# A change to a kernel

A Trainium2 kernel in raw Bass for eight cores. Each change is traced through the code before it is run; then its result is given, and at the end why.

## The inputs

From the reference program:

~~~python
kernel_name = 'mk_early_fusion_d1_tok_img256_r4_07d63d'
~~~

The reference program's inputs, by name, type and shape, before any split over the cores:

~~~text
x: float32 [8, 1, 1024, 64]
txt: float32 [8, 512, 64]
L0_tok_d_gamma_batched: float32 [1024, 1024]
L0_tok_Wq: float32 [64, 64]
L0_tok_bq: float32 [64]
L0_tok_Wk: float32 [64, 64]
L0_tok_bk: float32 [64]
L0_tok_Wv: float32 [64, 64]
L0_tok_bv: float32 [64]
L0_tok_Wo: float32 [64, 64]
L0_tok_bo: float32 [64]
L0_tok_prelu_a: float32 []
L0_attn_fw_norm: float32 [64]
L0_attn_fw_in_proj: float32 [256, 64]
L0_attn_fw_conv_w: float32 [128, 4]
L0_attn_fw_conv_b: float32 [128]
L0_attn_fw_x_proj: float32 [36, 128]
L0_attn_fw_dt_w: float32 [128, 4]
L0_attn_fw_dt_b: float32 [128]
L0_attn_fw_A_log: float32 [128, 16]
L0_attn_fw_D: float32 [128]
L0_attn_fw_out_proj: float32 [64, 128]
L0_attn_bw_norm: float32 [64]
L0_attn_bw_in_proj: float32 [256, 64]
L0_attn_bw_conv_w: float32 [128, 4]
L0_attn_bw_conv_b: float32 [128]
L0_attn_bw_x_proj: float32 [36, 128]
L0_attn_bw_dt_w: float32 [128, 4]
L0_attn_bw_dt_b: float32 [128]
L0_attn_bw_A_log: float32 [128, 16]
L0_attn_bw_D: float32 [128]
L0_attn_bw_out_proj: float32 [64, 128]
L0_ffn_attention_mask: float32 [8, 1, 1, 1024]
L0_ffn_wr: float32 [64, 1]
L0_ffn_br: float32 [1]
L0_ffn_w1: float32 [64, 256]
L0_ffn_b1: float32 [256]
L0_ffn_w2: float32 [256, 64]
L0_ffn_b2: float32 [64]
~~~

## The kernel

This version passes the check below. Parts that the changes do not touch are left out, as marked.

~~~python
from contextlib import ExitStack
import concourse.bass as bass
import concourse.mybir as mybir
from concourse.alu_op_type import AluOpType as ALU
F32 = mybir.dt.float32
BF16 = mybir.dt.bfloat16
ACT = mybir.ActivationFunctionType
AX_X = mybir.AxisListType.X
NCORES = 8
P = 128
DM = 64
TI, TX = 1024, 512
L = TI + TX
NT, NI = L // P, TI // P
DI = 128
NS = 16
RK = 4
CH = 512
NC = L // CH
TC = CH // P
HID = 4 * DM
KK = L // 2 - 1
EPS = 1e-5
TAPS = 4
UNITS = [(1, 2), (0, 0), (0, 1), (1, 1), (0, 2), (1, 0)]
NU = len(UNITS)
NORM_ORDER = [2, 0, 1]
FINAL_ORDER = [1, 2, 0]
HID_BANKS = [(0, 1), (2, 4), (0, 1)]
TPC, NSTRIP, PAIRS = 16, 4, 8
# ... lines 31 to 40 left out
    return sum(n for _, n in pack)
def at_least(eng, sem, value):
    if value > 0:
        eng.wait_ge(sem, value)
def build(nc, T, out):
    with ExitStack() as ctx:
        def sb(name, shape, dt=F32):
            return ctx.enter_context(nc.sbuf_tensor(name, shape, dt))
        def sem(name):
            return ctx.enter_context(nc.semaphore(name))
        psum = ctx.enter_context(nc.psum_tensor("psum", [P, 8, 512], F32))
        bank = [psum[:, i, :] for i in range(8)]
        W = {}
        packs = {}
        for pname, pack, _ in PACKS:
# ... lines 56 to 60 left out
        ident = W["ident"]
# ... lines 62 to 68 left out
        resid = sb("resid", [P, NT, DM])
# ... lines 70 to 79 left out
        xl_t = front[:, 4 * 2 * CH:4 * 2 * CH + L]
        gamma = sb("gamma", [P, 2, NI, CH])
# ... lines 82 to 94 stand in the diff
        delta = sb("delta", [P, 2, CH])
        soft = sb("soft", [P, CH])
# ... lines 97 to 99 left out
        c_all = sb("c_all", [P, 2, CH])
# ... lines 101 to 105 left out
        y_gate = sb("y_gate", [P, CH])
# ... lines 107 to 114 left out
        xl, sq3 = (b[:, :, :, :].rearrange("p c t d -> p (c t) d") for b in (x_mid, x_sq))
        x_sum, y_out = (b.rearrange("p (t d) -> p t d", t=NT) for b in
                        carve(x_rms[:, :, :, :, :].rearrange("p c t a d -> p (c t a d)"), *[NT * DM] * 2))
        stat3 = sb("stat3", [P, 12, NT])
        WT, Q, DOT = 4, 6, 8
# ... lines 120 to 124 left out
        x_in, txt_in = sem("x_in"), sem("text_in")
# ... lines 126 to 132 stand in the diff
        pick_done = sem("pick_filled")
        k_mm, k_copied, q_mm, q_copied = sem("k_multiplied"), sem("k_copied"), sem("q_multiplied"), sem("q_copied")
# ... lines 135 to 141 stand in the diff
        z_mm, z_copied, z_done = sem("gate_multiplied"), sem("gate_copied"), sem("gate_silu_done")
# ... lines 143 to 150 left out
        decay_done, drive_done = sem("decay_done"), sem("drive_done")
        u_in, u_driven = [[sem(f"{n}{i}") for i in range(2)] for n in ("u_spread", "pool_drive_done")]
        scanned, part_done, state_added = sem("scanned"), sem("c_product"), sem("state_added")
# ... lines 154 to 159 stand in the diff
        row_mm, row_copied = sem("weight_row_multiplied"), sem("weight_row_copied")
        hid_mm, hid_done = sem("hidden_multiplied"), sem("hidden_done")
        ffn_mm, y_t_done = sem("ffn_multiplied"), sem("ffn_out_copied")
        last_part = sem("last_c_product")
# ... lines 164 to 166 left out
        def tiles(c):
            return slice(TC * c, TC * (c + 1))
        def cols(c):
            return slice(CH * c, CH * (c + 1))
        def over(ap, n):
            t = ap.shape[1]
# ... lines 173 to 178 stand in the diff
            return (4, 7) if u < NU - 1 else (4,)
        def by_pool(J):
            return J % PAIRS in pool_pairs(J // PAIRS)
        def own(J):
            return sum(not by_pool(k) for k in range(J))
# ... lines 184 to 188 left out
        def unit_before(u):
# ... lines 190 to 195 stand in the diff
            other = c - 1 if d == 0 else c + 1
            return max(chunk_ready(x) for x in (c, other) if 0 <= x < NC)
        TURN_BANK = {2: 5, 0: 7, 1: 7}
        SCORE_BANK = [0, 2, 2, 4, 4, 4, 4, 4]
        FIRST_MIXED = 3
        MIXING = NI - FIRST_MIXED
# ... lines 202 to 209 stand in the diff
        def _(sp):
            sp.dma_start(front[0:FIRST_ROWS, 0:first_w], T["first"]).then_inc(x_in, 16)
            for i in range(8):
                hh, s = i // 4, 2 * (i % 4)
# ... lines 214 to 237 left out
        def _(pool):
# ... lines 239 to 255 left out
            def c_product(u, j):
# ... lines 257 to 259 left out
                if J >= PAIRS:
                    pool.wait_ge(state_added, 2 * (J - 3))
                if J == 0:
                    pool.wait_ge(sc_mixed, 4)
                if J == 4:
                    pool.wait_ge(ret_mm, 2 * NI)
# ... lines 266 to 292 stand in the diff
            pool.wait_ge(ssm_in, 16)
            g_.tensor_copy(pick[:, :, :], W["fold"].rearrange("p (m o) -> p m o", o=1).to_broadcast([P, 32, NS]))\
# ... lines 295 to 301 left out
            for u in range(NU):
                for j in range(PAIRS):
# ... lines 304 to 314 left out
                        drive_product(u, 0)
# ... lines 316 to 322 stand in the diff
            g_.tensor_tensor(y_out[:, 0:TC, :], y_out[:, 0:TC, :], x_sum[:, 0:TC, :], ALU.add).then_inc(out_ready, 1)
        @block.scalar
        def _(act):
            a = nc.scalar
            act.dma_start(resid[:, NI:NT, :], T["txt"].rearrange("p (t d) -> p t d", d=DM)).then_inc(txt_in, 16)
# ... lines 328 to 334 left out
            def queries(i):
                act.wait_ge(q_mm, i + 1)
                a.activation(q_ext[:, cols(i)], bank[i][:, :], ACT.Copy).then_inc(q_copied, 1)
            def values():
                act.wait_ge(v_mm, 1)
                a.activation(v_all[:, :, :], bank[4][:, :].rearrange("p (s d) -> p s d", s=NI), ACT.Copy).then_inc(v_copied, 1)
# ... lines 341 to 349 stand in the diff
            def normed(c):
                n = chunk_ready(c) - 1
                act.wait_ge(xn_turned, n + 1)
                a.activation(x_pair[0:DM, 3 + CH * c:3 + CH * (c + 1)], bank[TURN_BANK[c]][0:DM, :], ACT.Copy)
                a.activation(x_pair[DM:P, 2 + CH * c:2 + CH * (c + 1)], bank[TURN_BANK[c]][DM:P, :], ACT.Copy).then_inc(xn_copied, 1)
            def silu_x(u, source):
                d, c = UNITS[u]
                act.wait_ge(conv_mm, u + 1)
                a.activation(xc[:, d, cols(c)], source[:, :], ACT.Silu, bias=W["conv_b"][:, d:d + 1]).then_inc(silu_done, 1)
            def z_copy(u):
                d, c = UNITS[u]
                act.wait_ge(z_mm, u + 1)
                a.activation(sz[:, d, cols(c)], SIDE[:, :], ACT.Copy).then_inc(z_copied, 1)
            def silu_z(u):
                d, c = UNITS[u]
                act.wait_ge(z_copied, u + 1)
# ... lines 366 to 375 stand in the diff
            def raw(u):
                d, _ = UNITS[u]
                act.wait_ge(raw_mm, u + 1)
                at_least(act, delta_done, u)
                a.activation(soft[:, :], SIDE[:, :], ACT.Abs, bias=W["dt_b"][:, d:d + 1]).then_inc(abs_done, 1)
# ... lines 381 to 383 left out
            def softplus(u):
                act.wait_ge(abs_done, u + 1)
                a.activation(soft[:, :], soft[:, :], ACT.Exp, scale=-1.0).then_inc(sexp_done, 1)
                act.wait_ge(sexp_done, u + 1)
                a.activation(soft[:, :], soft[:, :], ACT.Ln, bias=1.0).then_inc(slog_done, 1)
            def b_copy(u):
                act.wait_ge(rep_mm, u + 1)
                at_least(act, drive_done, own(pair(u - 1, 0)))
                for slot in range(2):
                    at_least(act, u_driven[slot], u - 1)
                a.activation(b_all[:, u % 2, :], SIDE[:, :], ACT.Copy).then_inc(b_copied, 1)
# ... lines 395 to 398 left out
            def decays(J):
                u, j = divmod(J, PAIRS)
                d, _ = UNITS[u]
                for i in range(2):
                    act.wait_ge(dl_mm, 2 * J + i + 1)
                    o, n = bank[DL_BANK + 2 * (J % 2) + i], d * TPC + 2 * j + i
                    a.activation(o[:, :], o[:, :], ACT.Exp, scale=a_neg[:, n:n + 1]).then_inc(decay_done, 1)
# ... lines 406 to 421 left out
            b_copy(0)
            act.wait_ge(prep_v, 3)
# ... lines 424 to 433 stand in the diff
                act.wait_ge(ones_row, 1)
                for odd in range(2):
                    a.activation(xl_t[0:DM, cols(c)].rearrange("p (t o q) -> p t o q", o=2, q=P)[:, :, odd, :],
                                 SIDE[DM * odd:DM * (odd + 1), 0:2 * P].rearrange("p (t q) -> p t q", q=P),
                                 ACT.Copy).then_inc(xt_copied, 1)
            def weight_row(m):
                act.wait_ge(row_mm, m + 1)
                a.activation(w_row[:, cols(FINAL_ORDER[m])], bank[ROW_BANK[m]][:, :], ACT.Copy).then_inc(row_copied, 1)
            c_copy(0)
# ... lines 443 to 480 stand in the diff
                            raw(u + 1)
                        if j == 2 + late:
                            softplus(u + 1)
# ... lines 484 to 494 stand in the diff
                        turned(1)
            def hidden(m):
                for hg in range(2):
                    act.wait_ge(hid_mm, 2 * m + hg + 1)
                    a.activation(hid[:, hg, cols(FINAL_ORDER[m])], bank[HID_BANKS[m][hg]][:, :], ACT.Gelu_apprx_tanh,
                                 bias=W["b_1"][:, hg:hg + 1]).then_inc(hid_done, 1)
            def ffn_out(m):
                c = FINAL_ORDER[m]
                act.wait_ge(ffn_mm, m + 1)
                for odd in range(2):
                    rows = slice(DM * odd, DM * (odd + 1))
                    last = a.activation(y_t[rows, c * 256:(c + 1) * 256].rearrange("p (t q) -> p t q", q=P),
# ... lines 507 to 512 stand in the diff
            weight_row(2)
            turned(2)
# ... lines 515 to 520 left out
        def _(pe):
            t_ = nc.tensor
            def mm(o, lhsT, rhs, start=True, stop=True, **kw):
                return t_.matmul(o, lhsT, rhs, start=start, stop=stop, **kw)
# ... lines 525 to 537 left out
            def retain(p):
                hh, s = divmod(2 * p, NI)
                pe.wait_ge(sc_mixed, p + 1)
                if s == 0:
                    pe.wait_ge(silu_done, 1)
                    at_least(pe, ret_copied, hh)
                for i in range(2):
                    mm(Y_BANK[DM * i:DM * i + DM, :], v_all[:, s + i, :], mixed[:, 2 * (p % 2) + i, :],
                       start=s == 0, stop=s == NI - 2).then_inc(ret_mm, 1)
            def mixer_out(hh):
# ... lines 548 to 559 stand in the diff
                    pe.wait_ge(z_copied, 2)
                for q in range(TC):
                    last = t_.transpose(bank[TURN_BANK[c]][:, q * P:(q + 1) * P], x_rms[:, c, q, :, :].rearrange("p a d -> p (a d)"), ident)
                last.then_inc(xn_turned, 1)
            def conv_z(u):
                d, c = UNITS[u]
                at = CH * c + (2 if d == 0 else 3)
# ... lines 567 to 573 stand in the diff
                at_least(pe, added, u - 2)
                mm(SIDE[:, :], gate_w[:, d, :], x_pair[:, at:at + CH]).then_inc(z_mm, 1)
# ... lines 576 to 593 left out
            def b_rows(u):
                d, c = UNITS[u]
                pe.wait_ge(relu_done, u + 1)
                mm(SIDE[:, :], bc_w[:, d, 0, :], xc[:, d, cols(c)]).then_inc(rep_mm, 1)
            def c_rows(u):
# ... lines 599 to 604 stand in the diff
                if u < NU - 1:
                    pe.wait_ge(c_copied, min(u + 3, NU))
                    if u == NU - 2:
# ... lines 608 to 617 stand in the diff
            def spread(o, J, i, data, turned=0):
                k = 2 * (J % PAIRS) + i
# ... lines 620 to 623 left out
            def spread_delta(J, i):
                u = J // PAIRS
                pe.wait_ge(delta_done, u + 1)
                at_least(pe, scanned, 2 * (J - 2) + i + 1)
                if J < 2:
                    pe.wait_ge(sc_mixed, 1 + 2 * J)
                spread(bank[DL_BANK + 2 * (J % 2) + i], J, i, delta[:, u % 2, :]).then_inc(dl_mm, 1)
            def keep_clock(J):
                pe.wait_ge(scanned, 2 * (J - 2) + 1)
                pe.wait_ge(zeros_set, 1)
                mm(bank[DL_BANK + 2 * (J % 2)][:, :], zeros[:, 0:P], zeros[:, :])
# ... lines 635 to 652 left out
            def skip(u):
# ... lines 654 to 660 stand in the diff
                u, j = divmod(J, PAIRS)
                kk, s = (2 * j + i) // NSTRIP, strip(J, i)
                pe.wait_ge(part_done, J + 1)
                if J == NU * PAIRS - 1 and i == 1:
                    pe.wait_ge(last_part, 1)
# ... lines 666 to 698 left out
            for i in range(2):
                spread_du(0, i)
# ... lines 701 to 707 stand in the diff
                for q in range(2):
                    t = TC * c + 2 * q
# ... lines 710 to 716 stand in the diff
                    pe.wait_ge(added, NU - 1)
                if m == 2:
                    pe.wait_ge(gated, NU)
                for q in range(TC):
                    t = TC * FINAL_ORDER[m] + q
                    last = mm(bank[ROW_BANK[m]][:, q * P:(q + 1) * P], stat3[:, WT, t:t + 1].to_broadcast([P, P]), ident)
                last.then_inc(row_mm, 1)
            END = NU * PAIRS
            def spreads(J, K):
                for i in range(2):
                    spread_delta(J, i)
                    spread_du(K, i)
            def sums(J):
                for i in range(2):
                    add_state(J, i)
# ... lines 732 to 737 left out
            spreads(2, 2)
# ... lines 739 to 777 stand in the diff
# ... lines 778 to 793 left out
                if J % 2 == 0:
# ... lines 795 to 800 stand in the diff
                    if j == 1 + late:
# ... lines 802 to 841 left out
            def turn_out(m):
# ... lines 843 to 845 left out
                for t in range(TC * FINAL_ORDER[m], TC * (FINAL_ORDER[m] + 1), 2):
                    last = t_.transpose(bank[4 + t // 8][:, t % 8 * DM:(t % 8 + 2) * DM], y_t[:, t * DM:(t + 2) * DM], ident)
                last.then_inc(y_turned, 1)
            def ranks(k):
                j, lo, up = PIECES[k]
                pe.wait_ge(compared, k + 1)
                for t in range(lo, up):
# ... lines 853 to 858 stand in the diff
# ... lines 859 to 878 left out
        def _(dve):
# ... lines 880 to 887 left out
            def mix(p):
                hh, s = divmod(2 * p, NI)
                dve.wait_ge(sc_mm, 2 * p + 2)
                dve.wait_ge(gamma_in[p], 16)
# ... lines 892 to 909 stand in the diff
                    lambda: v.tensor_tensor(st(NW), st(NW), st(x), ALU.mult),
                    lambda: v.tensor_scalar(st(NW), st(NW), -0.5, 1.5, ALU.mult, ALU.add),
                    lambda: v.tensor_tensor(st(r), st(NW), st(R0), ALU.mult),
                ]
            def norm(c):
                n = chunk_ready(c) - 1
                x, xm, xn = resid[:, tiles(c), :], x_mid[:, c, :, :], x_sq[:, c, :, :]
                def st(k):
                    return stat[:, c, k, :]
                def both(k):
                    return stat[:, c, k:k + 2, :]
                twice = xm.rearrange("p t (o d) -> p t o d", o=1).to_broadcast([P, TC, 2, DM])
                factor = st(RSTD + 1).rearrange("p (t o q) -> p t o q", o=1, q=1).to_broadcast([P, TC, 2, DM])
                steps = [
# ... lines 924 to 931 left out
                    lambda: v.tensor_tensor(x_rms[:, c, :, :, :], twice, factor, ALU.mult),
# ... lines 933 to 949 stand in the diff
                dve.wait_ge(du_mm, 2 * own(J) + 2)
                if own_back(J, 3) is not None:
                    dve.wait_ge(scanned, 2 * own_back(J, 3) + 2)
                v.tensor_tensor(drive[:, own(J) % 3, :, :], psum[:, DU_BANK:DU_BANK + 2, :],
                                b_all[:, u % 2, :].rearrange("p (o t) -> p o t", o=1).to_broadcast([P, 2, CH]),
                                ALU.mult).then_inc(drive_done, 1)
# ... lines 956 to 959 left out
            def delta_x(u):
# ... lines 961 to 968 left out
                else:
                    v.tensor_tensor(du[:, u % 2, :], delta[:, u % 2, :], xc[:, d, cols(c)], ALU.mult).then_inc(du_done, 1)
            def scans(J, tiles=(0, 1)):
                u, j = divmod(J, PAIRS)
                d, c = UNITS[u]
# ... lines 974 to 982 stand in the diff
                    if by_pool(J):
                        slot = pool_pairs(u).index(j)
                        dve.wait_ge(u_driven[slot], u + 1)
# ... lines 986 to 990 left out
                    v.tensor_tensor_scan(o[:, way], bank[DL_BANK + 2 * (J % 2) + i][:, way], driven,
                                         0.0 if before is None else o[:, end:end + 1], ALU.mult, ALU.add).then_inc(scanned, 1)
            def gate(u):
                d, c = UNITS[u]
                dve.wait_ge(state_added, TPC * (u + 1))
                dve.wait_ge(skip_mm, u + 1)
# ... lines 997 to 1008 stand in the diff
            def taps(d):
# ... lines 1010 to 1015 left out
                v.tensor_scalar(gate_w[:, d, :], W["in_z"][:, d * DI:(d + 1) * DI], W["norm"][:, d:d + 1], None,
                                ALU.mult).then_inc(prep_v, 1)
# ... lines 1018 to 1020 left out
# ... lines 1021 to 1026 stand in the diff
            taps(0)
            for d in range(2):
                v.tensor_scalar(diag_w[:, d, :], ident, W["skip_d"][:, d:d + 1], None, ALU.mult).then_inc(prep_v, 1)
# ... lines 1030 to 1032 left out
            mix(2)
# ... lines 1034 to 1040 stand in the diff
                    lambda: v.tensor_reduce(st(S1), x, AX_X, ALU.add),
# ... lines 1042 to 1049 left out
                    lambda: v.tensor_tensor(st(WT), st(DOT), st(RSTD), ALU.mult),
# ... lines 1051 to 1069 stand in the diff
                    last = v.scalar_tensor_tensor(hi[:, j * P:(j + 1) * P], w_row[:, j * P:(j + 1) * P], w, W["before"],
                                                  ALU.is_le, ALU.mult, accum_out=row_sum[:, 0, j:j + 1])
                at = slice(max(lo, j + 1) * P, up * P)
                if at.start < at.stop:
                    slot = 1 if up == NT else 2
# ... lines 1075 to 1077 left out
            def last_c_product():
                J = NU * PAIRS - 1
                u, j = divmod(J, PAIRS)
                d, _ = UNITS[u]
# ... lines 1082 to 1130 stand in the diff
                if u == NU - 1 and j == 4:
# ... lines 1132 to 1134 left out
            last_c_product()
# ... lines 1136 to 1142 stand in the diff
                compare(k)
# ... lines 1144 to 1170 left out
    return np.ascontiguousarray(np.concatenate(parts, axis=1))
# ... lines 1172 to 1177 left out
    def both(n):
        return [np.asarray(I[f"L0_attn_{d}_{n}"]) for d in ("fw", "bw")]
    def side(arrays):
        return np.concatenate(arrays, axis=1)
    def down(*arrays):
        return np.concatenate(arrays, axis=0)
# ... lines 1184 to 1237 left out
~~~

## The check

Each version is built for the chip and then run in the instruction-level simulator with its race detector on. The run must end, and the outputs must be finite and agree with the reference within bounds. A version can fail by a data race, a semaphore race, a deadlock, NaN or inf, wrong values, a read of memory that it has not written, or a refusal by the build. The simulator fills memory that was never written with NaN and refuses most reads of bytes that still belong to an earlier tile.

## Change 1, to the kernel above

~~~diff
--- before.py
+++ after.py
@@ -82,13 +82,14 @@
         y_first = gamma[:, 0, :, :].rearrange("p (s i) t -> p s i t", i=2)
         v_all = sb("v_all", [P, NI, DM])
         r_t = sb("r_t", [P, 2, CH])
-        y_bias = sb("y_bias", [P, TC, DM])
-        y_neg = sb("y_neg", [P, TC, DM])
+        y_over = sb("y_over", [P, TC, DM])
+        y_under = sb("y_under", [P, TC, DM])
+        slope_neg = sb("slope_neg", [P, 1])
         x_mid = sb("x_mid", [P, NC, TC, DM])
         x_sq = sb("x_sq", [P, NC, TC, DM])
         x_rms = sb("x_rms", [P, NC, TC, 2, DM])
-        stat = sb("stat", [P, NC, 13, TC])
-        S1, MEAN, VAR, VE, LOG, R0, NW, RSTD = 0, 1, 2, 3, 5, 7, 9, 11
+        stat = sb("stat", [P, NC, 15, TC])
+        S1, MEAN, VAR, VE, LOG, R0, NW, RSTD, SLOPE, MIDDLE = 0, 1, 2, 3, 5, 7, 9, 11, 13, 14
         x_pair = sb("x_pair", [P, L + 8])
         xc = sb("xc", [P, 2, L])
         sz = sb("sz", [P, 2, L])
@@ -126,7 +127,7 @@
         gamma_in = [sem(f"gamma_in{i}") for i in range(8)]
         fills = sem("constants_filled")
         pool_fills, zeros_set = sem("pool_constants_filled"), sem("zeros_set")
-        prep_v = sem("weights_scaled")
+        prep_v, slope_set = sem("weights_scaled"), sem("slope_negated")
         prep_mm = sem("delta_weights_multiplied")
         prep_a = sem("weights_copied")
         a_exp = sem("a_exponential")
@@ -135,7 +136,10 @@
         v_mm, v_copied = sem("v_multiplied"), sem("v_copied")
         sc_mm, sc_mixed, ret_mm = sem("scores_multiplied"), sem("scores_mixed"), sem("retained_added")
         ret_copied, y_mm = sem("retained_copied"), sem("mixer_out_multiplied")
-        prelu = sem("prelu_step")
+        halves_done, prelu = sem("prelu_halves_done"), sem("prelu_done")
+        s1_done = sem("summed_up")
+        mean_done, var_done, ve_done = sem("mean_done"), sem("squares_summed"), sem("variance_done")
+        middle_done, resid_done = sem("middle_subtracted"), sem("resid_done")
         ln = sem("norm_step")
         ln_log, ln_exp = sem("norm_log"), sem("norm_exp")
         xn_turned, xn_copied = sem("normed_turned"), sem("normed_copied")
@@ -154,6 +158,7 @@
         skip_mm, gated, out_mm, added = sem("skip_multiplied"), sem("gated"), sem("out_multiplied"), sem("out_added")
         ones_row = sem("row_of_ones")
         n3 = sem("norm3_step")
+        mean3_done, var3_done, middle3_done = sem("norm3_mean_done"), sem("norm3_squares_summed"), sem("norm3_middle_subtracted")
         n3_log, n3_exp = sem("norm3_log"), sem("norm3_exp")
         x_summed = sem("x_summed")
         turned3, xt_copied = sem("turned3"), sem("xl_turned_copied")
@@ -173,6 +178,9 @@
             return ap.rearrange("p (t o) -> p t o", o=1).to_broadcast([P, t, n])
         def pair(u, j):
             return PAIRS * u + j
+        def states_of(d, k, n=1):
+            at = (k + TPC // 2) % TPC if d == 0 else k
+            return h[d][:, at, :] if n == 1 else h[d][:, at:at + n, :]
         def y_part(J):
             return (y_first if J < 4 else y_later)[:, J % 4]
         def pool_pairs(u):
@@ -190,6 +198,8 @@
             d, c = UNITS[u]
             before = c - 1 if d == 0 else c + 1
             return UNITS.index((d, before)) if 0 <= before < NC else None
+        def last_unit(c):
+            return max(k for k in range(NU) if UNITS[k][1] == c)
         def chunk_ready(c):
             return NORM_ORDER.index(c) + 1
         def needs(d, c):
@@ -202,8 +212,17 @@
         PIECES = [*((j, j, NT) for j in (TC, TC + 1)), *((j, TC, NT) for j in range(TC)),
                   *((j, j, NT) for j in range(TC + 2, NT)), *((j, j, TC) for j in range(TC))]
         ROW_BANK = [7, 7, 6]
-        PRELU_OPS, LN_OPS, N3_OPS = 3, 14, 15
-        NORM_AHEAD = {1: LN_OPS + 7, 6: 2 * LN_OPS + 7, 7: 3 * LN_OPS}
+        LN_STEPS, N3_STEPS, SUMS = 14, 15, 5
+        IMAGE_LN_STEPS = 6
+        def ln_at(n, i):
+            if n == 0:
+                return i
+            done = LN_STEPS + IMAGE_LN_STEPS * (n - 1)
+            return done + (max(i - 7, 0) if i < LN_STEPS else IMAGE_LN_STEPS)
+        def n3_at(m, i):
+            own_sums = m == len(FINAL_ORDER) - 1
+            return (N3_STEPS - SUMS) * m + (i if own_sums else max(i - SUMS, 0))
+        NORM_AHEAD = {2: ln_at(1, LN_STEPS), 8: ln_at(2, LN_STEPS)}
         DL_BANK, DU_BANK, Y_BANK, SIDE = 0, 4, bank[6], bank[7]
         LAST_OUT = bank[5]
         @block.sync
@@ -266,27 +285,25 @@
                     pool.wait_ge(du_done, 2)
                 if J in NORM_AHEAD:
                     pool.wait_ge(ln, NORM_AHEAD[J])
-                if u == NU - 2 and j == 5:
-                    pool.wait_ge(n3, 8)
+                if u == NU - 2 and j == 7:
+                    pool.wait_ge(n3, n3_at(0, 8))
                 if u == NU - 1 and j == 0:
-                    pool.wait_ge(n3, N3_OPS)
+                    pool.wait_ge(n3, n3_at(0, N3_STEPS))
                 if u == NU - 1 and j == 4:
-                    pool.wait_ge(n3, N3_OPS + 8)
+                    pool.wait_ge(n3, n3_at(1, 8))
                 if u == NU - 1 and j == 5:
-                    pool.wait_ge(n3, 2 * N3_OPS)
-                g_.tensor_tensor(y_part(J), h[d][:, 2 * j:2 * j + 2, :],
+                    pool.wait_ge(n3, n3_at(1, N3_STEPS))
+                g_.tensor_tensor(y_part(J), states_of(d, 2 * j, 2),
                                  c_all[:, u % 2, :].rearrange("p (o t) -> p o t", o=1).to_broadcast([P, 2, CH]),
                                  ALU.mult).then_inc(part_done, 1)
             def half_c_product(u, j):
                 J, (d, _) = pair(u, j), UNITS[u]
                 pool.wait_ge(scanned, 2 * J + 1)
                 pool.wait_ge(state_added, 2 * (J - 3))
-                g_.tensor_tensor(y_part(J)[:, 0, :], h[d][:, 2 * j, :], c_all[:, u % 2, :], ALU.mult).then_inc(part_done, 1)
+                g_.tensor_tensor(y_part(J)[:, 0, :], states_of(d, 2 * j), c_all[:, u % 2, :], ALU.mult).then_inc(part_done, 1)
             def drive_product(u, slot):
                 pool.wait_ge(u_in[slot], 32 * (u + 1))
                 pool.wait_ge(b_copied, u + 1)
-                if u == 0 and slot == 0:
-                    pool.wait_ge(ln, 2 * LN_OPS)
                 o = u_drive[:, slot, :, :]
                 g_.tensor_tensor(o, o, b_all[:, u % 2, :].rearrange("p (o t) -> p o t", o=1).to_broadcast([P, 2, CH]),
                                  ALU.mult).then_inc(u_driven[slot], 1)
@@ -316,7 +333,7 @@
                     if j == (3 if u == 0 else 4) and len(pool_pairs(u)) > 1:
                         drive_product(u, 1)
             for m, c in enumerate(FINAL_ORDER):
-                pool.wait_ge(n3, N3_OPS * (m + 1))
+                pool.wait_ge(n3, n3_at(m, N3_STEPS))
                 g_.tensor_tensor(x_sum[:, tiles(c), :], resid[:, tiles(c), :], xl[:, tiles(c), :], ALU.add).then_inc(x_summed, 1)
             pool.wait_ge(x_summed, NC)
             pool.wait_ge(final, 6)
@@ -341,9 +358,49 @@
             def retained(hh):
                 act.wait_ge(ret_mm, NI * (hh + 1))
                 a.activation(r_t[:, hh, :], Y_BANK[:, :], ACT.Copy).then_inc(ret_copied, 1)
+            def sum_up(target, x, func, done, **kw):
+                for t in range(TC):
+                    last = a.activation(target[t], x[t], func, **{k: f[t] if k in ("bias", "accum_out") else f for k, f in kw.items()})
+                last.then_inc(done, 1)
+            def tokens_of(ap, c):
+                return [ap[:, TC * c + t, :] for t in range(TC)]
+            def each(ap):
+                return [ap[:, t:t + 1] for t in range(TC)]
+            def relus(hh):
+                act.wait_ge(y_mm, hh + 1)
+                at_least(act, prelu, hh)
+                y = (SIDE, Y_BANK)[hh][:, 0:TC * DM].rearrange("p (t d) -> p t d", t=TC)
+                a.activation(y_over[:, :, :], y, ACT.Relu)
+                a.activation(y_under[:, :, :], y, ACT.Relu, scale=-1.0).then_inc(halves_done, 1)
+            def mean_and_squares(c):
+                act.wait_ge(s1_done, c + 1)
+                a.activation(stat[:, c, MIDDLE, :], stat[:, c, S1, :], ACT.Copy, scale=1.0 / DM)
+                a.activation(stat[:, c, MEAN, :], stat[:, c, S1, :], ACT.Copy, scale=-1.0 / DM).then_inc(mean_done, 1)
+                act.wait_ge(mean_done, c + 1)
+                sum_up([x_sq[:, c, t, :] for t in range(TC)], tokens_of(resid, c), ACT.Square, var_done,
+                       bias=each(stat[:, c, MEAN, :]), accum_out=each(stat[:, c, VAR, :]))
+            def variance(c):
+                act.wait_ge(var_done, c + 1)
+                a.activation(stat[:, c, VE, :], stat[:, c, VAR, :], ACT.Copy, scale=1.0 / DM, bias=EPS)
+                a.activation(stat[:, c, VE + 1, :], stat[:, c, VAR, :], ACT.Copy, scale=(1.0 + EPS) / DM, bias=EPS * EPS)\
+                    .then_inc(ve_done, 1)
+            def middle(c):
+                sum_up([x_mid[:, c, t, :] for t in range(TC)], tokens_of(resid, c), ACT.Identity, middle_done,
+                       bias=each(stat[:, c, MEAN, :]))
+            def new_resid(c):
+                n = chunk_ready(c) - 1
+                act.wait_ge(ln, ln_at(n, LN_STEPS))
+                act.wait_ge(middle_done, c + 1)
+                for t in range(TC):
+                    last = a.activation(resid[:, TC * c + t, :], x_mid[:, c, t, :], ACT.Identity,
+                                        scale=stat[:, c, SLOPE, t:t + 1], bias=stat[:, c, MIDDLE, t:t + 1])
+                last.then_inc(resid_done, 1)
             def root(c):
                 n = chunk_ready(c) - 1
-                act.wait_ge(ln, LN_OPS * n + 7)
+                if n == 0:
+                    act.wait_ge(ln, ln_at(0, 7))
+                else:
+                    act.wait_ge(ve_done, c + 1)
                 a.activation(stat[:, c, LOG:LOG + 2, :], stat[:, c, VE:VE + 2, :], ACT.Ln).then_inc(ln_log, 1)
                 act.wait_ge(ln_log, n + 1)
                 a.activation(stat[:, c, R0:R0 + 2, :], stat[:, c, LOG:LOG + 2, :], ACT.Exp, scale=-0.5).then_inc(ln_exp, 1)
@@ -366,10 +423,11 @@
                 a.activation(sz[:, d, cols(c)], sz[:, d, cols(c)], ACT.Silu).then_inc(z_done, 1)
             def session(u):
                 nc.scalar.preload_act_table_set("silu_and_others")
+                if u == 1:
+                    silu_z(0)
+                silu_x(u, SIDE)
                 if u == 2:
-                    silu_z(0)
                     silu_z(1)
-                silu_x(u, SIDE)
                 if u > 1:
                     silu_z(u)
                 nc.scalar.preload_act_table_set("natural_log_exp_and_others")
@@ -424,10 +482,30 @@
             decays(0)
             def root3(m):
                 c = FINAL_ORDER[m]
-                act.wait_ge(n3, N3_OPS * m + 6)
+                act.wait_ge(n3, n3_at(m, 6))
                 a.activation(stat3[:, LOG, tiles(c)], stat3[:, VE, tiles(c)], ACT.Ln).then_inc(n3_log, 1)
                 act.wait_ge(n3_log, m + 1)
                 a.activation(stat3[:, R0, tiles(c)], stat3[:, LOG, tiles(c)], ACT.Exp, scale=-0.5).then_inc(n3_exp, 1)
+            def copy_out(u):
+                _, c = UNITS[u]
+                o = SIDE if u < NU - 1 else LAST_OUT
+                act.wait_ge(out_mm, u + 1)
+                if c in FINAL_ORDER[:2] and u == last_unit(c):
+                    sum_up(tokens_of(resid, c), [o[:, t * DM:(t + 1) * DM] for t in range(TC)], ACT.Copy, added,
+                           accum_out=each(stat3[:, S1, tiles(c)]))
+                else:
+                    a.activation(resid[:, tiles(c), :], o[:, 0:TC * DM].rearrange("p (t d) -> p t d", t=TC), ACT.Copy)\
+                        .then_inc(added, 1)
+            def mean_and_squares3(m):
+                c = FINAL_ORDER[m]
+                act.wait_ge(added, last_unit(c) + 1)
+                a.activation(stat3[:, MEAN, tiles(c)], stat3[:, S1, tiles(c)], ACT.Copy, scale=-1.0 / DM).then_inc(mean3_done, 1)
+                act.wait_ge(mean3_done, m + 1)
+                sum_up(tokens_of(sq3, c), tokens_of(resid, c), ACT.Square, var3_done,
+                       bias=each(stat3[:, MEAN, tiles(c)]), accum_out=each(stat3[:, VAR, tiles(c)]))
+            def middle3(m):
+                c = FINAL_ORDER[m]
+                sum_up(tokens_of(xl, c), tokens_of(resid, c), ACT.Identity, middle3_done, bias=each(stat3[:, MEAN, tiles(c)]))
             def turned(m):
                 c = FINAL_ORDER[m]
                 act.wait_ge(turned3, m + 1)
@@ -443,38 +521,50 @@
             decays(1)
             retained(0)
             decays(2)
+            relus(0)
+            mean_and_squares(0)
+            decays(3)
+            variance(0)
+            root(0)
+            middle(0)
             z_copy(0)
-            root(0)
-            decays(3)
+            decays(4)
             normed(0)
-            decays(4)
             session(1)
+            decays(5)
             raw(1)
-            decays(5)
-            softplus(1)
-            b_copy(1)
             decays(6)
             retained(1)
+            softplus(1)
+            decays(7)
+            relus(1)
+            b_copy(1)
+            mean_and_squares(1)
+            decays(8)
             c_copy(1)
-            decays(7)
+            variance(1)
+            root(1)
+            middle(1)
+            decays(9)
+            new_resid(0)
             z_copy(1)
-            decays(8)
-            root(1)
-            normed(1)
-            decays(9)
-            z_copy(2)
             for u in range(1, NU):
                 for j in range(PAIRS):
-                    if u == NU - 2 and j == 7:
-                        root3(0)
-                    if u == NU - 1 and j == 5:
+                    if (u, j) == (1, 2):
+                        session(2)
+                    if (u, j) == (NU - 1, 5):
                         root3(1)
-                    if u == 1 and j == 1:
-                        session(2)
                     if pair(u, j) + 2 < NU * PAIRS:
                         decays(pair(u, j) + 2)
+                    if (u, j) == (NU - 2, 7):
+                        root3(0)
+                    if (u, j) == (1, 0):
+                        normed(1)
+                        z_copy(2)
+                    if (u, j) == (1, 1):
+                        new_resid(1)
+                    late = 1 if u == 1 else 0
                     if u + 1 < NU:
-                        late = 1 if u == 1 else 0
                         if j == 0 and u > 1:
                             session(u + 1)
                         if j == 1 + late:
@@ -484,11 +574,16 @@
                             b_copy(u + 1)
                         if j == 3 + late:
                             c_copy(u + 1)
+                    if (u, j) == (NU - 1, 0):
+                        turned(0)
+                        weight_row(0)
+                    if j == (5 if u < NU - 1 else 1):
+                        copy_out(u - 1)
+                    if (u, j) in ((NU - 2, 6), (NU - 1, 2)):
+                        mean_and_squares3(u + 2 - NU)
+                        middle3(u + 2 - NU)
                     if u + 2 < NU and j == 6:
                         z_copy(u + 2)
-                    if u == NU - 1 and j == 0:
-                        turned(0)
-                        weight_row(0)
                     if u == NU - 1 and j == 6:
                         weight_row(1)
                     if u == NU - 1 and j == 7:
@@ -507,6 +602,7 @@
                                         bank[HID_BANKS[m][0]][rows, :].rearrange("p (t o q) -> p t o q", o=2, q=P)[:, :, odd, :],
                                         ACT.Identity, bias=W["b_2"][rows, 0:1])
                 last.then_inc(y_t_done, 1)
+            copy_out(NU - 1)
             root3(2)
             nc.scalar.preload_act_table_set("gelu_apprx_tanh_and_others")
             hidden(0)
@@ -548,12 +644,14 @@
                 pe.wait_ge(ret_copied, hh + 1)
                 if hh == 0:
                     pe.wait_ge(c_copied, 1)
+                o = (SIDE, Y_BANK)[hh]
+                mm(o[:, 0:TC * DM], ident, W["b_o"].rearrange("p (o d) -> p o d", o=1).to_broadcast([P, TC, DM]), stop=False)
                 for i in range(TC):
-                    last = mm((SIDE, Y_BANK)[hh][:, i * DM:(i + 1) * DM], r_t[:, hh, i * P:(i + 1) * P], W["w_o2"])
+                    last = mm(o[:, i * DM:(i + 1) * DM], r_t[:, hh, i * P:(i + 1) * P], W["w_o2"], start=False, stop=i == TC - 1)
                 last.then_inc(y_mm, 1)
             def turn(c):
                 n = chunk_ready(c) - 1
-                pe.wait_ge(ln, LN_OPS * n + 12)
+                pe.wait_ge(ln, ln_at(n, 12))
                 if c == 0:
                     pe.wait_ge(z_copied, 1)
                 if c == 1:
@@ -567,7 +665,7 @@
                 pe.wait_ge(xn_copied, needs(d, c))
                 if u == 0:
                     pe.wait_ge(prep_v, 2)
-                    pe.wait_ge(prelu, 1)
+                    pe.wait_ge(halves_done, 1)
                 if u == 1:
                     pe.wait_ge(prep_v, 7)
                     pe.wait_ge(c_copied, 2)
@@ -599,6 +697,18 @@
                 d, c = UNITS[u]
                 pe.wait_ge(b_copied, u + 1)
                 mm(SIDE[:, :], bc_w[:, d, 1, :], xc[:, d, cols(c)]).then_inc(c_mm, 1)
+            def stood(u):
+                _, c = UNITS[u]
+                if u < NU - 1:
+                    o = SIDE
+                else:
+                    pe.wait_ge(drive_done, own(NU * PAIRS))
+                    o = LAST_OUT
+                pe.wait_ge(ln, ln_at(0, LN_STEPS))
+                if c < TI // CH:
+                    pe.wait_ge(resid_done, c + 1)
+                at_least(pe, added, u)
+                mm(o[:, 0:TC * DM], ident, resid[:, tiles(c), :], stop=False)
             def project(u):
                 d, _ = UNITS[u]
                 pe.wait_ge(gated, u + 1)
@@ -608,10 +718,12 @@
                         pe.wait_ge(row_copied, 1)
                     o = SIDE
                 else:
-                    pe.wait_ge(drive_done, own(NU * PAIRS))
                     o = LAST_OUT
+                if u < NU - 1:
+                    stood(u)
                 for i in range(TC):
-                    last = mm(o[:, i * DM:(i + 1) * DM], y_gate[:, i * P:(i + 1) * P], W["out_w"][:, d * DM:(d + 1) * DM])
+                    last = mm(o[:, i * DM:(i + 1) * DM], y_gate[:, i * P:(i + 1) * P], W["out_w"][:, d * DM:(d + 1) * DM],
+                              start=False, stop=i == TC - 1)
                 last.then_inc(out_mm, 1)
             def strip(J, i):
                 return (2 * J + i) % NSTRIP
@@ -654,7 +766,7 @@
                 d, c = UNITS[u]
                 at_least(pe, gated, u)
                 if u == 0:
-                    pe.wait_ge(prelu, PRELU_OPS + 1)
+                    pe.wait_ge(halves_done, 2)
                 pe.wait_ge(prep_v, 7)
                 mm(Y_BANK[:, :], diag_w[:, d, :], xc[:, d, cols(c)], skip_group_check=True).then_inc(skip_mm, 1)
             def add_state(J, i):
@@ -701,7 +813,7 @@
             retain(1)
             def turn3(m):
                 c = FINAL_ORDER[m]
-                pe.wait_ge(n3, N3_OPS * (m + 1))
+                pe.wait_ge(n3, n3_at(m, N3_STEPS))
                 pe.wait_ge(added, (NU - 2, NU - 1, NU - 1)[m])
                 at_least(pe, row_copied, min(m, 1) + (m == 1))
                 at_least(pe, xt_copied, 2 * m)
@@ -710,7 +822,7 @@
                     last = t_.transpose(SIDE[:, q * P:(q + 1) * P], xl[:, t:t + 2, :].rearrange("p t d -> p (t d)"), ident)
                 last.then_inc(turned3, 1)
             def weight_rows(m):
-                pe.wait_ge(n3, N3_OPS * m + 14)
+                pe.wait_ge(n3, n3_at(m, 14))
                 if m == 0:
                     pe.wait_ge(xt_copied, 2)
                 if m == 1:
@@ -739,39 +851,39 @@
             mixer_out(0)
             score(5)
             retain(4)
+            spreads(3, 3)
             conv_z(0)
-            keep_clock(3)
-            spreads(3, 3)
-            turn(0)
-            retain(5)
             score(6)
             for i in range(2):
                 spread_delta(4, i)
+            retain(5)
+            turn(0)
+            score(7)
             conv_x(1, SIDE)
-            score(7)
+            spreads(5, 5)
             raw_delta(1)
-            spreads(5, 5)
             retain(6)
+            spreads(6, 6)
+            retain(7)
+            for i in range(2):
+                spread_delta(7, i)
+            mixer_out(1)
             pe.wait_ge(pick_done, 5)
             b_rows(1)
-            spreads(6, 6)
-            retain(7)
-            c_rows(1)
-            mixer_out(1)
-            spreads(7, 8)
+            for i in range(2):
+                spread_du(8, i)
             for i in range(2):
                 spread_delta(8, i)
-            conv_z(1)
-            skip(0)
-            for J in range(4):
-                sums(J)
             for i in range(2):
                 spread_du(9, i)
-            for J in (4, 5):
+            c_rows(1)
+            spreads(9, 10)
+            skip(0)
+            for J in (0, 1):
                 sums(J)
-            turn(1)
-            spreads(9, 10)
-            conv_z(2)
+            conv_z(1)
+            for J in range(2, 6):
+                sums(J)
             for J in range(PAIRS, END):
                 u, j = divmod(J, PAIRS)
                 if (u, j) == (NU - 1, 1):
@@ -795,6 +907,9 @@
                     sums(J - 2)
                     sums(J - 1)
                 if u == 1 and j == 0:
+                    turn(1)
+                    conv_z(2)
+                if u == 1 and j == 1:
                     conv_x(2, SIDE)
                 if u + 1 < NU:
                     late = 1 if u == 1 else 0
@@ -853,6 +968,7 @@
                     last = mm(bank[3][:, t:t + 1], higher[:, j, t * P:(t + 1) * P], ones_b[:, 0:1],
                               start=False, stop=k == len(PIECES) - 1, skip_group_check=True)
                 last.then_inc(ranked, 1)
+            stood(NU - 1)
             project(NU - 1)
             hidden(0)
             hidden(1)
@@ -892,18 +1008,13 @@
                 at_least(dve, ret_mm, 2 * (p - 1))
                 at, b = slice(2 * (p % 2), 2 * (p % 2) + 2), SCORE_BANK[p]
                 v.tensor_tensor(mixed[:, at, :], gamma[:, hh, s:s + 2, :], psum[:, b:b + 2, :], ALU.mult).then_inc(sc_mixed, 1)
-            def prelus(hh):
-                n = PRELU_OPS * hh
-                dve.wait_ge(y_mm, hh + 1)
-                y = (SIDE, Y_BANK)[hh][:, 0:TC * DM].rearrange("p (t d) -> p t d", t=TC)
-                bias = W["b_o"].rearrange("p (o d) -> p o d", o=1).to_broadcast([P, TC, DM])
-                at_least(dve, prelu, n)
-                v.tensor_tensor(y_bias[:, :, :], y, bias, ALU.add).then_inc(prelu, 1)
-                dve.wait_ge(prelu, n + 1)
-                v.tensor_scalar(y_neg[:, :, :], y_bias[:, :, :], 0.0, W["slope"][:, 0:1], ALU.min, ALU.mult).then_inc(prelu, 1)
-                dve.wait_ge(prelu, n + 2)
-                v.scalar_tensor_tensor(resid[:, tiles(hh), :], y_bias[:, :, :], 0.0, y_neg[:, :, :], ALU.max, ALU.add)\
+            def prelu_and_sum(hh):
+                dve.wait_ge(halves_done, hh + 1)
+                dve.wait_ge(slope_set, 1)
+                v.scalar_tensor_tensor(resid[:, tiles(hh), :], y_under[:, :, :], slope_neg[:, 0:1], y_over[:, :, :], ALU.mult, ALU.add)\
                     .then_inc(prelu, 1)
+                dve.wait_ge(prelu, hh + 1)
+                v.tensor_reduce(stat[:, hh, S1, :], resid[:, tiles(hh), :], AX_X, ALU.add).then_inc(s1_done, 1)
             def newton(st, r, x):
                 return [
                     lambda: v.tensor_tensor(st(NW), st(R0), st(R0), ALU.mult),
@@ -933,17 +1044,36 @@
                     lambda: v.tensor_tensor(xn, xm, over(st(RSTD), DM), ALU.mult),
                     lambda: v.scalar_tensor_tensor(x, xn, 2.0, x, ALU.mult, ALU.add),
                 ]
-                assert len(steps) == LN_OPS
+                assert len(steps) == LN_STEPS
                 for i, step in enumerate(steps):
-                    at_least(dve, ln, LN_OPS * n + i)
-                    if i == 0 and c < TI // CH:
-                        dve.wait_ge(prelu, PRELU_OPS * (c + 1))
-                    if i == 0 and c >= TI // CH:
+                    at_least(dve, ln, ln_at(0, i))
+                    if i == 0:
                         dve.wait_ge(txt_in, 16)
                     if i == 7:
                         dve.wait_ge(ln_exp, n + 1)
                     step().then_inc(ln, 1)
                     yield i
+            def image_norm(c):
+                n = chunk_ready(c) - 1
+                def st(k):
+                    return stat[:, c, k, :]
+                def both(k):
+                    return stat[:, c, k:k + 2, :]
+                twice = x_mid[:, c, :, :].rearrange("p t (o d) -> p t o d", o=1).to_broadcast([P, TC, 2, DM])
+                factor = st(RSTD + 1).rearrange("p (t o q) -> p t o q", o=1, q=1).to_broadcast([P, TC, 2, DM])
+                steps = [
+                    *newton(both, RSTD, VE),
+                    lambda: v.tensor_tensor(x_rms[:, c, :, :, :], twice, factor, ALU.mult),
+                    lambda: v.tensor_scalar(st(SLOPE), st(RSTD), 2.0, 1.0, ALU.mult, ALU.add),
+                ]
+                assert len(steps) == IMAGE_LN_STEPS
+                for i, step in enumerate(steps):
+                    at_least(dve, ln, ln_at(n, 7 + i) if i < IMAGE_LN_STEPS - 1 else ln_at(n, 12))
+                    if i == 0:
+                        dve.wait_ge(ln_exp, n + 1)
+                    if i == 4:
+                        dve.wait_ge(middle_done, c + 1)
+                    step().then_inc(ln, 1)
             def products(J):
                 u = J // PAIRS
                 dve.wait_ge(b_copied, u + 1)
@@ -974,9 +1104,9 @@
                 before = unit_before(u)
                 way, end = (slice(None), CH - 1) if d == 0 else (slice(None, None, -1), 0)
                 for i in tiles:
-                    o = h[d][:, 2 * j + i, :]
-                    if u == 1 and j < 4:
-                        dve.wait_ge(state_added, 2 * j + 2)
+                    o = states_of(d, 2 * j + i)
+                    if u == 1 and j >= 4:
+                        dve.wait_ge(state_added, 2 * (j - 4) + 2)
                     if before is not None:
                         dve.wait_ge(scanned, 2 * pair(before, j) + i + 1)
                         dve.wait_ge(part_done, pair(before, j) + 1)
@@ -997,12 +1127,6 @@
                 dve.wait_ge(z_done, u + 1)
                 at_least(dve, out_mm, u)
                 v.tensor_tensor(y_gate[:, :], Y_BANK[:, :], sz[:, d, cols(c)], ALU.mult).then_inc(gated, 1)
-            def add_out(u):
-                _, c = UNITS[u]
-                dve.wait_ge(out_mm, u + 1)
-                at_least(dve, added, u)
-                x, o = resid[:, tiles(c), :], SIDE if u < NU - 1 else LAST_OUT
-                v.tensor_tensor(x, x, o[:, 0:TC * DM].rearrange("p (t d) -> p t d", t=TC), ALU.add).then_inc(added, 1)
             def steps_of(norm_steps, n):
                 for _ in range(n):
                     next(norm_steps)
@@ -1021,6 +1145,7 @@
             dve.wait_ge(ssm_in, 16)
             taps(1)
             mix(0)
+            v.tensor_scalar(slope_neg[:, :], W["slope"], -1.0, None, ALU.mult).then_inc(slope_set, 1)
             dve.wait_ge(a_exp, 1)
             v.tensor_scalar(a_neg[:, :], a_neg[:, :], -1.0, None, ALU.mult).then_inc(prep_v, 1)
             mix(1)
@@ -1034,7 +1159,9 @@
             dve.wait_ge(pool_fills, 1)
             def norm3(m, steps):
                 c = FINAL_ORDER[m]
-                x, y, sq = resid[:, tiles(c), :], xl[:, tiles(c), :], sq3[:, tiles(c), :]
+                y, sq = xl[:, tiles(c), :], sq3[:, tiles(c), :]
+                x = LAST_OUT[:, 0:TC * DM].rearrange("p (t d) -> p t d", t=TC)
+                own_sums = m == len(FINAL_ORDER) - 1
                 def st(k):
                     return stat3[:, k, tiles(c)]
                 todo = [
@@ -1051,19 +1178,25 @@
                     lambda: v.tensor_scalar(st(WT), st(WT), W["b_r"][:, 0:1], None, ALU.add),
                     lambda: v.tensor_tensor(y, y, over(st(RSTD), DM), ALU.mult),
                 ]
-                assert len(todo) == N3_OPS
+                assert len(todo) == N3_STEPS
                 for i in steps:
-                    at_least(dve, n3, N3_OPS * m + i)
+                    if i < SUMS and not own_sums:
+                        continue
+                    at_least(dve, n3, n3_at(m, i))
                     if i == 0:
-                        dve.wait_ge(added, max(k + 1 for k in range(NU) if UNITS[k][1] == c))
+                        dve.wait_ge(out_mm, last_unit(c) + 1)
+                    if i == SUMS and not own_sums:
+                        dve.wait_ge(var3_done, m + 1)
                     if i == 6:
                         dve.wait_ge(ffn_in, 16)
+                    if i == 6 and not own_sums:
+                        dve.wait_ge(middle3_done, m + 1)
                     if i == 8:
                         dve.wait_ge(n3_exp, m + 1)
                     todo[i]().then_inc(n3, 1)
             def compare(k):
                 j, lo, up = PIECES[k]
-                dve.wait_ge(n3, N3_OPS * FINAL_ORDER.index(j // TC) + 14)
+                dve.wait_ge(n3, n3_at(FINAL_ORDER.index(j // TC), 14))
                 dve.wait_ge(row_copied, 2 if up == NT else 3)
                 w, hi = stat3[:, WT, j:j + 1], higher[:, j, :]
                 if lo == j:
@@ -1082,49 +1215,46 @@
                 dve.wait_ge(scanned, 2 * J + 2)
                 dve.wait_ge(c_copied, u + 1)
                 dve.wait_ge(state_added, 2 * (J - 3))
-                v.tensor_tensor(y_part(J)[:, 1, :], h[d][:, 2 * j + 1, :], c_all[:, u % 2, :], ALU.mult).then_inc(last_part, 1)
-            BEFORE_ROOT, AFTER_ROOT = range(8), range(8, N3_OPS)
+                v.tensor_tensor(y_part(J)[:, 1, :], states_of(d, 2 * j + 1), c_all[:, u % 2, :], ALU.mult).then_inc(last_part, 1)
+            BEFORE_ROOT, AFTER_ROOT = range(8), range(8, N3_STEPS)
             END = NU * PAIRS
-            norm_0, norm_1 = norm(0), norm(1)
             def scans_and_mix(J):
                 scans(J, (0,))
                 mix(FIRST_MIXED + J)
                 if J == 2:
-                    steps_of(norm_0, 5)
+                    prelu_and_sum(0)
+                if J == 3:
+                    image_norm(0)
                 scans(J, (1,))
             products(0)
             scans_and_mix(0)
             products(1)
             scans_and_mix(1)
             products(2)
-            prelus(0)
-            steps_of(norm_0, 7)
             scans_and_mix(2)
             products(3)
-            steps_of(norm_0, 2)
             scans_and_mix(3)
             scans_and_mix(4)
             products(5)
             scans(5)
+            products(6)
+            scans(6)
             finish_delta(1)
             delta_x(1)
-            products(6)
-            scans(6)
+            scans(7, (0,))
+            prelu_and_sum(1)
             products(8)
-            prelus(1)
-            steps_of(norm_1, 7)
-            scans(7)
-            steps_of(norm_1, 7)
+            scans(7, (1,))
             for J in range(PAIRS, END):
                 u, j = divmod(J, PAIRS)
                 if J + 1 < END and not by_pool(J + 1):
                     products(J + 1)
+                if (u, j) == (1, 1):
+                    image_norm(1)
                 scans(J)
                 if j == (2 if u == 1 else 1):
                     gate(u - 1)
-                if j == (6 if u < NU - 1 else 4):
-                    add_out(u - 1)
-                if u == NU - 2 and j == 6:
+                if u == NU - 2 and j == 7:
                     norm3(0, BEFORE_ROOT)
                 if u == NU - 1 and j == 0:
                     norm3(0, AFTER_ROOT)
@@ -1136,7 +1266,6 @@
             compare(0)
             gate(NU - 1)
             compare(1)
-            add_out(NU - 1)
             norm3(2, BEFORE_ROOT)
             norm3(2, AFTER_ROOT)
             for k in range(2, len(PIECES)):
~~~

### Trace

1. The diff, hunk by hunk.
- Buffers: `y_over`, `y_under`, `slope_neg`; `stat` grows to 15 rows.
- Semaphores: `slope_set`, `halves_done`, `s1_done`, mean/var/ve/middle/resid ones, and the norm3 trio.
- Helpers: `states_of` rotates `h[0]` by 8; `last_unit`, `ln_at`, `n3_at`.
- Pool: new `ln`/`n3` thresholds; `states_of`; one `ln` wait dropped.
- ACT: relus, squares, means, `new_resid`, `copy_out`, `middle3`; the order moves.
- PE: bias and residual enter PSUM through `ident` (SIDE, bank 6, bank 5); the order moves.
- DVE: `prelu_and_sum`, `image_norm`, shortened `norm3`; `add_out` is gone.

2. Do the counts agree? `NORM_ORDER` is [2,0,1]. `norm(2)` makes 14 increments, and each image norm makes 4 Newton steps plus 2. Chunk 0 (n=1) starts at `ln_at(1,7)`=14 and ends at 20; chunk 1 runs 20 to 26. `turn(0)` waits `ln_at(1,12)`=19, reached by the fifth step, the `x_rms` write. The last step waits 19, exactly what precedes it. For norm3, m=0 skips five steps, so `n3_at(0,15)`=10; m=1 ends at 20; m=2 runs 20 to 35. `root3(0)` waits `n3_at(0,6)`=1, the VE step. They agree.

3. Is the arithmetic kept? The old residual was x + 2·xm·rstd. The new one is `x_mid`·(2·rstd+1) plus `MIDDLE`=+mean, the same. `MEAN` is −S1/DM, so `Square` with that bias gives centred squares. `VE+1` is var(1+eps)+eps², the product of both normalisers. PReLU is relu(y) + (−slope)·relu(−y). `ident` times `b_o` adds b_o to every row, as the old DVE broadcast did.

4. Does rotating `h[0]` break an overlay? `y_first` is `gamma[:, 0]`, eight rows of CH, and the old wait guarded j<4 at `2*j+2`. The overlay declaration of `h` is left out, but the numbers fit `h[0]` lying over gamma's 16 rows. Now state 8 lands at row 0, so j=4 waits `state_added` 2, and j=7 waits 8. States 0 to 7 land in the second half, read only by mixes 4 to 7; those retire before `spread_delta(8)`, since PE passed `retain(7)`. The scan carry, the c products and the scans all use `states_of`. Sound.

5. First ACT trips: can the chain lock? `relus(0)` needs `y_mm` 1; `mixer_out(0)` needs `ret_copied` 1, from `retained(0)` just earlier. `mean_and_squares(0)` needs `s1_done` 1, from DVE inside J=2, which needs `decays(2)` (done) and mix(5) (score(5), ahead on PE). `decays(3)` then needs `spreads(3,3)`, placed before `conv_z(0)`. `image_norm(0)` needs `ln_exp` 2 and `middle_done` 1, both before `z_copy(0)` on ACT. `turn(0)` needs `z_copied` 1 and ln 19; score(6), needed by mix(6), is ahead of it. No cycle there.

6. Middle trips. `conv_x(1)` needs `normed(0)`, after `decays(4)`, whose spread is already issued. `spread_delta(7)` needs scanned(5), hence `decays(5)`, which precedes `raw(1)`. `mixer_out(1)` needs `retained(1)`, after `decays(6)`. `relus(1)` needs `y_mm` 2; `b_copy(1)` follows from `b_rows(1)`. `mean_and_squares(1)` needs DVE past `scans(7,(0,))`: `decays(7)` and `softplus(1)` are earlier on ACT, and the pool drive product follows its J=2 wait of ln 20, met at J=3 on DVE. `products(8)` needs `spread_du(8)`, after `b_rows(1)`. It moves on.

7. Into unit 1. Pool J=8 waits ln 26; `image_norm(1)` at (1,1) needs `products(10)` (du 10 is in `spreads(9, 10)`), `ln_exp` 3 and `middle_done` 2, and nothing from that pool trip. `turn(1)` needs ln 25 and `z_copied` 2, with `z_copy(1)` after `new_resid(0)`. ACT (1,0) then runs `normed(1)` and `z_copy(2)`; `session(2)` at (1,2) follows `conv_x(2)` at PE j=1. `gate(0)` needs `z_done` 1 from session(1). It progresses.

8. Who orders `resid` now? `new_resid(c)` waits ln and `middle_done`, and prelu precedes through `s1_done`. `stood` waits `resid_done` c+1 and `added` u before PE reads it; `copy_out` writes after `out_mm`. Chunk 2 needs ln 14 in place of `resid_done`. The pool's final sum waits n3 at `n3_at(2,15)`, which rests on `n3_exp` 3, raised on ACT after `copy_out(5)` in FIFO. Ordered.

9. SIDE reuse: `conv_z(u)` waits `added` u−2, now raised by ACT; `copy_out(u-1)` at j=5 comes before `z_copy(u+2)` at j=6. For u=5, `copy_out(4)` sits at j=1 after `weight_row(0)` at j=0, matching `row_copied` 1 in `project(4)`. The PE line that calls `project(4)` is left out; ACT has issued `decays(43)` by then, so a call up to trip 43 is safe. The old DVE use at j=4 and the gate at j=1 fit that.

10. Late norms: `mean_and_squares3(0)` waits `added` 4 after `copy_out(3)`; m=1 waits 5 after `copy_out(4)`. DVE step 5 waits `var3_done`, step 6 `middle3_done`, so overwriting `sq3` and reading `xl` are covered.

11. Bank 5 at the end. `copy_out(5)` reads `LAST_OUT` on ACT after `out_mm` 6; DVE `norm3(2)` steps 0 and 2 read it after the same wait (`x = LAST_OUT[...]`). Nothing orders the two reads. The Trainium skill's PSUM page says two engines on one bank and quadrant collide, reads against reads included, so this is a hardware hazard. Whether the detector counts two reads as conflicting is not shown; no byte is written by either. The next writer, `turn_out(1)`, needs `y_t_done`, after `copy_out(5)` and `root3(2)` on ACT, and `root3(2)` waits six DVE steps.

12. PSUM groups: `start` on the full 256 columns sets their bits, then four `start=False` slices add, which is how the skill's PSUM page describes accumulation. `stop` falls only on the last slice; `last_mm` has no effect on data. A builder group check is not visible. Operands: `accum_out` and the [P,1] biases that the change gives Square and Identity are legal on ACT, and Relu, Copy and Identity sit in every table set. Space grows by about 100 bytes per partition.

13. Weighing: no count, value or cycle fails in the printed lines. The riskiest access is the pair of unordered bank 5 reads, a possible bank conflict; its bytes are guarded by `out_mm` before and `root3(2)` after. The unseen `project(4)` position comes second. The forecast is a pass, with the bank conflict as the main alternative.

Verdict before the run: it passes the check (chance of passing: 66 in 100).

### Result

The version failed with a data race.

~~~text
PsumBankConflict: PSUM bank conflict (core 0): Activation READ(psum) and the earlier DVE READ(psum) both use PSUM bank 5, partitions 0-31, and nothing orders them: the earlier instruction is DVE instruction #220 and engine Activation is only synchronized with DVE instructions through #217.
Prior Instruction I-2941 : DVE TensorReduce wait:S[out_multiplied]>=6 out=[dt.float32@stat3_set:[[144, 128], [1, 4]]] in=[dt.float32@psum_set+2560:[[4096, 128], [64, 4], [1, 64]]] op=AluOpType.add axis=AxisListType.X  update:S[norm3_step]++1
Current Instruction I-882 : ACT Activation wait:S[out_multiplied]>=6 out=[dt.float32@resid_set:[[768, 128], [1, 256]]] in=[dt.float32@psum_set+2560:[[4096, 128], [1, 256]], 0, 1, 0] func=ActivationFunctionType.Copy  update:S[out_added]++1
~~~

## Trying a fix

Step 11 found this: DVE #220, the `TensorReduce` of `norm3(2)`, and the ACT copy of `copy_out(5)` both read bank 5 after only `out_multiplied` 6. The DVE must wait for `added` 6 instead, which also covers its later reads of `LAST_OUT`.

~~~diff
--- before.py
+++ after.py
@@ -1185,5 +1185,5 @@
                     at_least(dve, n3, n3_at(m, i))
                     if i == 0:
-                        dve.wait_ge(out_mm, last_unit(c) + 1)
+                        dve.wait_ge(added, last_unit(c) + 1)
                     if i == SUMS and not own_sums:
                         dve.wait_ge(var3_done, m + 1)
~~~

Step 0 runs only for chunk 0, where the count is 6, the last one `copy_out` raises. The ACT read has then ended, and its own `out_mm` wait still orders the PE write first. No cycle appears: `copy_out(NU - 1)` needs `gate(NU - 1)`, which precedes `norm3(2)` on DVE, and it stands before `root3(2)` on ACT. The remaining risk is a second fault, hidden so far, in the last part or in left-out lines. Chance of passing: 88 in 100.

The patched version passed the check.

The pass confirms that the missing order was the fault; the patched version was not run on a chip. The patch cures it, giving up any overlap of the sums of `norm3(2)` with the last copy. The cause's "must wait for `added` 6 instead" is too strong: an `n3` wait before that copy on ACT would also order the reads. Its "later reads of `LAST_OUT`" guesses at left-out norm steps.

## Why change 1 failed

The Trainium skill's PSUM page decides the case: two engines on one bank and quadrant at once collide, reads against reads included. Before the change the last output had one reader of the bank, DVE's `add_out`, and `norm3` took `resid` after `added`. On a chip the harm comes when the reads overlap: the page measured a collision error and mostly wrong data for ScalarE and VectorE reads.

The trace in hindsight. Step 11 found the very pair and its missing order, then let it go with "Whether the detector counts two reads as conflicting is not shown; no byte is written by either." Step 13 ranked it as the main alternative. The assumption was that a conflict needs a write. The page that step 11 itself cited makes two reads a collision, and the result reports such a bank conflict as a data race, a class that the check lists. The printed waits settled the order beforehand: `act.wait_ge(out_mm, u + 1)` and `dve.wait_ge(out_mm, last_unit(c) + 1)` both ask for 6, with no wait between the two readers.

Step 11 also claimed more than is printed: the body of norm step 2 and the wait in `turn_out` stand in left-out lines. The recounted totals (14, 20, 26 for `ln`; 10, 20, 35 for `n3`) hold. No second fault showed: the patched version passed with the call place of `project(4)`, which the trace had left open, as it was.

To carry over. When a change moves a PSUM result's consumers onto both ScalarE and VectorE, look for a wait between the two readers as well as on the matmul: reads of the same bank and quadrant by two engines must be ordered.
